# A change to a kernel

A Trainium2 kernel in Tile. Each change is traced through the code before it is run; then its result is given, and at the end why.

## The inputs

From the reference program:

~~~python
kernel_name = 'mk_seq_preln_d2_jaxref_r4_c1d18b'
~~~

The reference program's inputs, by name, type and shape:

~~~text
L0_attn_x: float32 [4, 1024, 256]
L0_attn_w_attn: float32 [256, 768]
L0_attn_b_attn: float32 [768]
L0_attn_w_proj: float32 [256, 256]
L0_attn_b_proj: float32 [256]
L0_ffn_router_w: float32 [256, 4]
L0_ffn_router_b: float32 [4]
L0_ffn_wq: float32 [4, 256, 256]
L0_ffn_bq: float32 [4, 256]
L0_ffn_wk: float32 [4, 256, 256]
L0_ffn_bk: float32 [4, 256]
L0_ffn_wv: float32 [4, 256, 256]
L0_ffn_bv: float32 [4, 256]
L0_ffn_wo: float32 [4, 256, 256]
L0_ffn_bo: float32 [4, 256]
L1_attn_Wq: float32 [256, 256]
L1_attn_Wk: float32 [256, 256]
L1_attn_Wv: float32 [256, 256]
L1_attn_Wo: float32 [256, 256]
L1_ffn_gate_w: float32 [256, 64]
L1_ffn_shared_gate_w: float32 [256, 1]
L1_ffn_shared_gate_up_w: float32 [256, 1024]
L1_ffn_shared_down_w: float32 [512, 256]
L1_ffn_expert_gate_up_w: float32 [64, 256, 256]
L1_ffn_expert_down_w: float32 [64, 128, 256]
~~~

## The kernel

This version passes the check below. Parts that the changes do not touch are left out, as marked.

~~~python
from contextlib import ExitStack
import numpy as np
import concourse.bass as bass
import concourse.tile as tile
from concourse import mybir
from concourse.masks import make_identity
from concourse._compat import with_exitstack
F32 = mybir.dt.float32
BF16 = mybir.dt.bfloat16
U32 = mybir.dt.uint32
I32 = mybir.dt.int32
AF = mybir.ActivationFunctionType
ALU = mybir.AluOpType
AX = mybir.AxisListType
PSUM = bass.MemoryType.PSUM
DRAM = bass.MemoryType.DRAM
P = 128
B, T, C = 4, 1024, 256
H, HD = 16, 16
VW = HD + 1
NG = 4
NT = T // P
NTOK = B * T
E0 = 4
E1, TOPK, CAP = 64, 8, 128
I1, IS = 128, 512
EPS = 1e-5
NEG = -1.0e12
# ... lines 29 to 44 stand in the diff
        nc = self.nc
        self.const = ctx.enter_context(tc.tile_pool(name="const", bufs=1))
# ... lines 47 to 52 stand in the diff
            t = self.xpool.tile([P, NT, C], F32, tag=f"x{b}", name=f"x{b}")
            queue = nc.scalar if b else nc.sync
            queue.dma_start(out=t, in_=ins["x"][b].rearrange("(i p) c -> p i c", p=P))
            self.x.append(t)
        self.ident = self.const.tile([P, P], F32, tag="ident", name="ident")
# ... lines 58 to 72 stand in the diff
            nc.vector.bn_stats(st, x[:, i, :])
            nc.vector.bn_aggr(mv[:, i, :], st)
        rstd = self.small.tile([P, NT], F32, tag="rstd", name="rstd")
        nc.vector.tensor_scalar(rstd, mv[:, :, 1], EPS, None, ALU.add)
        nc.scalar.activation(rstd, rstd, AF.Sqrt)
        nc.vector.reciprocal(rstd, rstd)
        shift = self.small.tile([P, NT], F32, tag="shift", name="shift")
        nc.vector.scalar_tensor_tensor(shift, mv[:, :, 0], -1.0, rstd, ALU.mult, ALU.mult)
        for i in range(NT):
            nc.gpsimd.tensor_scalar(
                rows[:, i, 0:C], x[:, i, :], rstd[:, i : i + 1], shift[:, i : i + 1],
                ALU.mult, ALU.add,
            )
        yield
        yield
        yield
        xnT = (pool or self.npool).tile([P, 2, T], F32, tag="xnT", name="xnT")
        for h in range(2):
            pt = ps.tile([P, 2, 4, P], F32, tag="s", name="pt")
            for q in range(4):
                for c in range(2):
                    nc.tensor.transpose(
                        pt[:, c, q, :], rows[:, 4 * h + q, c * P : (c + 1) * P], self.ident
                    )
            nc.scalar.copy(
                xnT[:, :, h * 512 : (h + 1) * 512], pt.rearrange("p c q t -> p c (q t)")
            )
            if h == 0:
                yield
        self.xnT_of[b] = xnT
    def open_attention(self, ctx):
        tc, nc = self.tc, self.nc
        self.ps = ctx.enter_context(tc.tile_pool(name="ps", bufs=2, space=PSUM))
        self.ps_m = ctx.enter_context(tc.tile_pool(name="ps_m", bufs=3, space=PSUM))
        self.ps_av = ctx.enter_context(tc.tile_pool(name="ps_av", bufs=1, space=PSUM))
        self.qk = ctx.enter_context(tc.tile_pool(name="qk", bufs=3))
        self.pp = ctx.enter_context(tc.tile_pool(name="pp", bufs=6))
        self.p2 = ctx.enter_context(tc.tile_pool(name="p2", bufs=2))
        held = ctx.enter_context(tc.tile_pool(name="held", bufs=1))
# ... lines 112 to 137 left out
    def project(self, w, g, xnT, name, n=NT):
        nc = self.nc
        pt = self.ps.tile([P, 2, 512], F32, tag="s", name=name)
# ... lines 141 to 151 left out
    def project_v(self, w, xnT, v, n=NT):
# ... lines 153 to 192 left out
        first = n if n <= 4 else (n + 1) // 2
        halves = [(0, first * P)] + ([(first * P, (n - first) * P)] if n > first else [])
# ... lines 195 to 211 left out
        q, half, _ = step
# ... lines 213 to 221 left out
        width = o["nq"] * P - self.exp_from(o, kt, causal)
# ... lines 223 to 229 left out
        masks, after = [], []
# ... lines 231 to 298 left out
        pm = self.ps_m.tile([P, 512], F32, tag="t", name="pm")
# ... lines 300 to 308 left out
        first = kt == u["kts"][0]
# ... lines 310 to 335 left out
        pt = self.ps_m.tile([P, 4, 4, 32], F32, tag="t", name="py")
# ... lines 337 to 351 left out
    def project_out(self, y, wo, give, n=NT):
# ... lines 353 to 375 left out
        def give(i, m, po):
            xs = self.x[b][:, i : i + m, :]
            self.nc.vector.tensor_tensor(xs, po, xs, ALU.add)
        return give
    def run_attention(self, jobs, causal):
        with self.tc.manual_schedule(engines={mybir.EngineType.PE}):
            self._run_attention(jobs, causal)
    def _run_attention(self, jobs, causal):
        units = [u for job in jobs for u in self.units_of(job, causal)]
        ahead, behind, starts = [], [], {}
# ... lines 386 to 395 left out
        def begin(name, u, parts, now=False):
# ... lines 397 to 400 left out
        def settle(parts):
            for _ in parts:
                pass
            if parts in running:
                running.remove(parts)
# ... lines 406 to 416 left out
                u["job"]["y"] = self.p2.tile([P, NT, C], F32, tag="y", name="y", bufs=1)
            yield from parts
        def make_qk(u):
            yield from u["job"]["make_qk"](u["job"], u["g"])
        def values(u):
            yield from u["job"]["values"](u["job"])
        def finish(u):
            for o in units:
# ... lines 425 to 433 stand in the diff
                continue
            if u["g"] == 0:
                at = max(u["first"] - 24, before)
                before = u["first"]
                starts.setdefault(at, []).append(("prepare", u, prepare))
            at = max(0, u["first"] - 6)
            if held[2:]:
                at = max(at, min(u["first"], held[-3] + lead))
# ... lines 442 to 444 left out
        for tick in range(len(ahead) + lead + 4):
# ... lines 446 to 464 left out
            while late and late[0][0] <= tick:
# ... lines 466 to 469 left out
                if kt == u["kts"][-1] and half == 1:
# ... lines 471 to 474 left out
                    if u["g"] == NG - 1 and u["last"]:
                        begin("finish", u, finish(u))
                        ended.append(u["finish"])
            if b is not None and len(b[0]["es"][b[1][0]]) == 2:
                late += [(tick + 2 + h, b[0], b[1][0], h) for h in range(2)]
            for _ in range((len(running) + 3) // 4):
# ... lines 481 to 489 stand in the diff
        return t
    def load_row(self, pool, name, src):
# ... lines 492 to 494 left out
    def layer0_attn(self):
        tc, nc, ins = self.tc, self.nc, self.ins
        wp, rp = self.w1, self.r1
# ... lines 498 to 507 left out
        kc = self.p2.tile([P, T], F32, tag="kc", name="kc")
        nc.sync.dma_start(out=kc, in_=ins["pos_rows"])
        self.ffn_constants()
        jobs = []
        for b in range(B):
# ... lines 513 to 533 left out
            def finish(job, b=b):
                yield from self.project_out(job["y"], wo, self.add_to_x(b))
                yield from self.route0(b)
            jobs.append(dict(n=NT, prepare=prepare, make_qk=make_qk, values=values, finish=finish))
        self.run_attention(jobs, causal=True)
# ... lines 539 to 550 stand in the diff
        nc.sync.dma_start(out=self.rw, in_=ins["r_w"].rearrange("(c p) e -> p c e", p=P))
        self.rb = rp.tile([P, E0], F32, tag="rb", name="rb")
        nc.sync.dma_start(out=self.rb, in_=ins["r_b"].to_broadcast([P, E0]))
        self.tie = rp.tile([P, E0, E0], F32, tag="tie", name="tie")
        nc.gpsimd.memset(self.tie, 1.0)
        nc.gpsimd.affine_select(
            self.tie, self.tie, pattern=[[1, E0], [-1, E0]], compare_op=ALU.is_gt, fill=0.0, base=0,
            channel_multiplier=0,
        )
        self.f_bq = rp.tile([P, E0, NG], F32, tag="bq", name="bq")
        self.f_bk = rp.tile([P, E0, NG], F32, tag="bk", name="bk")
        nc.sync.dma_start(out=self.f_bq, in_=ins["f_bq"])
# ... lines 563 to 587 stand in the diff
            self.base, pattern=[[T, E0]], base=0, channel_multiplier=0,
            allow_small_or_imprecise_dtypes=True,
        )
        self.tiles = rp.tile([1, NT], F32, tag="tiles", name="tiles")
        nc.gpsimd.iota(
            self.tiles, pattern=[[P, NT]], base=0, channel_multiplier=0,
            allow_small_or_imprecise_dtypes=True,
        )
        self.neg = rp.tile([P, 1], F32, tag="neg", name="neg")
# ... lines 597 to 603 stand in the diff
        yield
        pl = self.ps_m.tile([P, 512], F32, tag="t", name="pl")
        lg = pl[:, 0 : NT * E0].rearrange("p (i e) -> p i e", e=E0)
# ... lines 607 to 612 left out
        pr = sm.tile([P, NT, E0], F32, tag="pr", name="pr")
# ... lines 614 to 625 left out
        mem = sm.tile([P, NT, E0], F32, tag="mem", name="mem")
        nc.vector.tensor_scalar(mem, rank, 1.5, None, ALU.is_lt)
        counts = sm.tile([P, NT + 1, E0], F32, tag="counts", name="counts")
# ... lines 629 to 634 left out
        pc = self.ps_m.tile([P, 512], F32, tag="t", name="pc")
# ... lines 636 to 647 left out
        cnt = rp.tile([P, E0], F32, tag=f"cnt{b}", name="cnt")
# ... lines 649 to 655 left out
        at = sm.tile([P, NT, E0], F32, tag="at", name="at")
# ... lines 657 to 660 left out
        dest = rp.tile([P, NT, 2], U32, tag=f"dest{b}", name="dest")
# ... lines 662 to 669 left out
        sent = []
# ... lines 671 to 684 left out
    def softmax(self, out, logits, n):
        nc = self.nc
        m = self.small.tile([P, NT], F32, tag="sm_m", name="sm_m")
        nc.vector.tensor_reduce(m, logits, AX.X, ALU.max)
        nc.vector.tensor_tensor(out, logits, m.unsqueeze(2).to_broadcast([P, NT, n]), ALU.subtract)
        nc.scalar.activation(out, out, AF.Exp)
        nc.vector.tensor_reduce(m, out, AX.X, ALU.add)
        nc.vector.reciprocal(m, m)
        nc.vector.tensor_tensor(out, out, m.unsqueeze(2).to_broadcast([P, NT, n]), ALU.mult)
    def layer0_ffn(self):
        tc, nc, ins = self.tc, self.nc, self.ins
        nf = self.small.tile([1, E0], F32, tag="nf", name="nmax")
# ... lines 697 to 699 left out
        def load(e):
            wp = self.w1
            return dict(
                q=self.load_w(wp, "wq", ins["f_wq"][e], 512),
                k=self.load_w(wp, "wk", ins["f_wk"][e], 512),
                v=self.load_w(wp, "wv", ins["f_wv"][e], C),
                o=self.load_w(wp, "wo", ins["f_wo"][e], C),
            )
        w = load(0)
        for e in range(E0):
# ... lines 710 to 715 left out
            for n in tc.Switch(count, NT + 1):
                jobs = [self.expert0(b, e, n, w, bias) for b in range(B)]
# ... lines 718 to 722 left out
                else:
                    for job in jobs:
                        for _ in job.get("then", ()):
                            pass
            w = following
    def expert0(self, b, e, n, w, bias):
# ... lines 729 to 743 stand in the diff
            xT = self.npool.tile([P, 2, T], F32, tag="xnT", name="xT")
            for h in range((n + 3) // 4):
                m = min(4, n - 4 * h)
                pt = self.ps.tile([P, 2, 4, P], F32, tag="s", name="pt")
# ... lines 748 to 776 left out
        def give(i, m, po):
            os = self.pp.tile([P, 4, C], F32, tag="e", name="os")
            nc.vector.tensor_tensor(
                os[:, 0:m], po, bias.unsqueeze(1).to_broadcast([P, m, C]), ALU.add
            )
            r0 = e * T + i * P
            nc.gpsimd.dma_start(
                out=self.xc[b][r0 : r0 + m * P, :].rearrange("(i p) c -> p i c", p=P), in_=os[:, 0:m]
            )
# ... lines 786 to 789 left out
    def combine0(self, b):
# ... lines 791 to 793 left out
        got = []
# ... lines 795 to 801 left out
        for i in range(NT):
            g = self.got.tile([P, 2, C], F32, tag="g", name="g")
            for k in range(2):
                nc.gpsimd.indirect_dma_start(
                    out=g[:, k, :], out_offset=None, in_=self.xc[b][:, :],
                    in_offset=bass.IndirectOffsetOnAxis(ap=r["dest"][:, i, k : k + 1], axis=0),
# ... lines 808 to 810 left out
            if len(got) > 2:
                add()
        yield
        while got:
            add()
            yield
# ... lines 817 to 822 stand in the diff
            wo = self.load_w(self.w1, "wo", ins["b_wo"], C)
            wqs = self.load_w(self.w1, "wq", ins["b_wqs"], 512)
            wks = self.load_w(self.w1, "wk", ins["b_wks"], 512)
            cos = wp.tile([P, T], F32, tag="cos", name="cos")
            sin = wp.tile([P, T], F32, tag="sin", name="sin")
            one = wp.tile([P, 1], F32, tag="one", name="one")
# ... lines 829 to 831 left out
            jobs = []
            for b in range(B):
# ... lines 834 to 839 left out
                def make_qk(job, g):
# ... lines 841 to 844 left out
                    for a, w, ws in ((qa, wq, wqs), (ka, wk, wks)):
                        t = self.p2.tile([P, T], F32, tag="kc", name="rot")
# ... lines 847 to 853 left out
                        nc.vector.scalar_tensor_tensor(
                            t, pb, 0.25 if a is qa else 1.0, sin, ALU.mult, ALU.mult
                        )
                        nc.gpsimd.tensor_tensor(a, a, t, ALU.add)
                        yield
                jobs.append(dict(
# ... lines 860 to 1104 stand in the diff
    k.layer1_ffn()
def _strips(w):
    w = np.asarray(w)
    out = np.zeros((*w.shape[:-1], H, 32), w.dtype)
# ... lines 1109 to 1118 left out
def _constants():
    row = np.arange(P) % 32
    pos = np.arange(T, dtype=np.float32)
    pos_rows = np.zeros((P, T), np.float32)
    pos_rows[row == ROW_BIAS] = pos
    pos_rows[row == ROW_MAX] = 1.0
    half = HD // 2
    inv = np.float32(10000.0) ** (-np.arange(0, half, dtype=np.float32) * np.float32(2.0) / np.float32(HD))
    ang = pos[None, :] * inv.astype(np.float32)[:, None]
    cos_rows = np.zeros((P, T), np.float32)
    sin_rows = np.zeros((P, T), np.float32)
    for r in range(P):
        d = r % 32
        if d < HD:
            cos_rows[r] = np.cos(ang[d // 2])
            sin_rows[r] = np.sin(ang[d // 2]) * (1.0 if d % 2 else -1.0)
# ... lines 1135 to 1142 stand in the diff
    n = {k: np.asarray(v) for k, v in i.items()}
    bq, bk = (_strips(n["L0_ffn_b" + c]) for c in "qk")
    d = dict(
# ... lines 1146 to 1158 left out
        g_w=n["L1_ffn_gate_w"], sg_w=n["L1_ffn_shared_gate_w"], sgu_w=n["L1_ffn_shared_gate_up_w"],
# ... lines 1160 to 1167 left out
    ins = {
        k: nc.dram_tensor(f"in_{k}", a.shape, mybir.dt.from_np(a.dtype), kind="ExternalInput").ap()
        for k, a in arrays.items()
    }
# ... lines 1172 to 1181 left out
~~~

## The check

Each version is built for the chip and then run in the instruction-level simulator with its race detector on. The run must end, and the outputs must be finite and agree with the reference within bounds. A version can fail by a data race, a semaphore race, a deadlock, NaN or inf, wrong values, a read of memory that it has not written, or a refusal by the build. The simulator fills memory that was never written with NaN and refuses most reads of bytes that still belong to an earlier tile. Tile gives a tile its slot at its first write; tiles of one tag take their slots in the order in which the code first writes them, while other ready work may be reordered; a deadlock over slots is found when the kernel is built.

## Change 1, to the kernel above

~~~diff
--- before.py
+++ after.py
@@ -29,16 +29,9 @@
 ROW_BIAS = 16
 ROW_MAX = 17
 GAP = 4
-XW = C + E1
+XW = C + E1 + 1
 NROW = NTOK + CAP
-def interleave(a, b):
-    streams = [s for s in (a, b) if s is not None]
-    while streams:
-        for s in list(streams):
-            try:
-                next(s)
-            except StopIteration:
-                streams.remove(s)
+NSLOT = E1 * CAP
 class Kernel:
     def __init__(self, ctx, tc, ins, out):
         self.tc, self.nc, self.ins, self.out = tc, tc.nc, ins, out
@@ -47,6 +40,7 @@
         self.xpool = ctx.enter_context(tc.tile_pool(name="x", bufs=1))
         self.npool = ctx.enter_context(tc.tile_pool(name="xnT", bufs=2))
         self.small = ctx.enter_context(tc.tile_pool(name="small", bufs=2))
+        self.sent = []
         self.x = []
         self.xnT_of = {}
         for b in range(B):
@@ -58,15 +52,12 @@
         make_identity(nc, self.ident)
         self.ones = self.const.tile([1, P], F32, tag="ones", name="ones")
         nc.gpsimd.memset(self.ones, 1.0)
-    def layernorm(self, b, ps, rows, pool):
-        for _ in self.norm(b, ps, rows, pool):
-            pass
-        return self.xnT_of[b]
+        self.z = self.const.tile([P, NTOK // P], F32, tag="z", name="z")
     def norm(self, b, ps, rows=None, pool=None):
         nc = self.nc
         x = self.x[b]
         if rows is None:
-            rows = self.rows.tile([P, NT, C], F32, tag="rows", name="rows")
+            rows = self.new_rows()
         mv = self.small.tile([P, NT, 2], F32, tag="mv", name="mv")
         for i in range(NT):
             st = self.small.tile([P, 6], F32, tag="st", name="st")
@@ -425,9 +416,10 @@
                 if o["job"] is u["job"]:
                     settle(o["divide"])
             yield from u["job"]["finish"](u["job"])
-            yield from u["job"].get("then", ())
+            if "then" in u["job"]:
+                slow.append(u["job"]["then"])
         held = []
-        ended, divides = [], []
+        ended, divides, slow = [], [], []
         before = 0
         for u in units:
             if u["k"]:
@@ -481,9 +473,13 @@
                 parts = running.pop(0)
                 if next(parts, self) is not self:
                     running.append(parts)
+            if slow and next(slow[0], self) is self:
+                slow.pop(0)
         assert not late
         while running:
             settle(running[0])
+        for parts in slow:
+            settle(parts)
     def load_w(self, pool, name, src, width):
         t = pool.tile([P, 2, width], F32, tag=name, name=name)
         self.nc.sync.dma_start(out=t, in_=src.rearrange("(c p) n -> p c n", p=P))
@@ -539,12 +535,13 @@
     def open_ffn(self, ctx):
         tc = self.tc
         self.r1 = ctx.enter_context(tc.tile_pool(name="r1", bufs=1))
-        self.rows = ctx.enter_context(tc.tile_pool(name="rows", bufs=2))
         self.got = ctx.enter_context(tc.tile_pool(name="got", bufs=3))
         self.w1 = ctx.enter_context(tc.tile_pool(name="w1", bufs=2))
         dram = ctx.enter_context(tc.tile_pool(name="d1", bufs=1, space=DRAM))
         self.xc = [dram.tile([E0 * T, C], F32, tag=f"xc{b}", name=f"xc{b}") for b in range(B)]
         self.routed = {}
+    def new_rows(self, width=C):
+        return self.rows.tile([P, NT, width], F32, tag="rows", name="rows")
     def ffn_constants(self):
         nc, ins, rp, fp = self.nc, self.ins, self.r1, self.f1
         self.rw = rp.tile([P, 2, E0], F32, tag="rw", name="rw")
@@ -563,25 +560,26 @@
         nc.sync.dma_start(out=self.f_bk, in_=ins["f_bk"])
         nc.vector.tensor_scalar(self.f_bq, self.f_bq, 0.5, None, ALU.mult)
         self.n_of = rp.tile([1, B, E0], F32, tag="n_of", name="n_of")
-        zeros = fp.tile([P, C], F32, tag="zeros", name="zeros")
-        nc.gpsimd.memset(zeros, 0.0)
+        empty = fp.tile([P, XW], F32, tag="empty", name="empty")
+        nc.gpsimd.memset(empty, 0.0)
+        nc.gpsimd.iota(
+            empty[:, XW - 1 : XW], pattern=[[0, 1]], base=NTOK, channel_multiplier=1,
+            allow_small_or_imprecise_dtypes=True,
+        )
+        zeros = empty[:, 0:C]
         for b in range(B):
             nc.sync.dma_start(
                 out=self.xc[b].rearrange("(i p) c -> p i c", p=P),
                 in_=zeros.unsqueeze(1).to_broadcast([P, E0 * NT, C]),
             )
-        self.before = rp.tile([P, P], F32, tag="before", name="before")
-        nc.gpsimd.memset(self.before, 1.0)
+        nc.sync.dma_start(
+            out=self.xs[0:NSLOT, :].rearrange("(e p) c -> p e c", p=P),
+            in_=empty.unsqueeze(1).to_broadcast([P, E1, XW]),
+        )
+        nc.sync.dma_start(out=self.out[NTOK:NROW, :], in_=zeros)
         nc.gpsimd.affine_select(
             self.before, self.before, pattern=[[1, P]], compare_op=ALU.is_gt, fill=0.0, base=0,
             channel_multiplier=-1,
-        )
-        self.allones = rp.tile([P, P], F32, tag="allones", name="allones")
-        nc.gpsimd.memset(self.allones, 1.0)
-        self.place = fp.tile([P, T], F32, tag="place", name="place")
-        nc.gpsimd.iota(
-            self.place, pattern=[[1, T]], base=0, channel_multiplier=0,
-            allow_small_or_imprecise_dtypes=True,
         )
         self.base = rp.tile([P, E0], F32, tag="base", name="base")
         nc.gpsimd.iota(
@@ -597,7 +595,7 @@
         nc.sync.dma_start(out=self.neg, in_=ins["neg_rows"])
     def route0(self, b):
         nc, rp, sm = self.nc, self.r1, self.small
-        rows = self.rows.tile([P, NT, C], F32, tag="rows", name="rows")
+        rows = self.new_rows()
         yield from self.norm(b, self.ps, rows)
         xnT = self.xnT_of[b]
         yield
@@ -729,15 +727,18 @@
         nc = self.nc
         cnt = self.routed[b]["cnt"]
         def prepare(job):
-            rows = self.rows.tile([P, NT, C], F32, tag="rows", name="xr")
+            rows = self.new_rows()
             nc.sync.dma_start(
                 out=rows[:, 0:n],
                 in_=self.xc[b][e * T : e * T + n * P, :].rearrange("(i p) c -> p i c", p=P),
             )
             kc = self.p2.tile([P, T], F32, tag="kc", name="kc")
+            nc.gpsimd.iota(
+                kc[:, 0 : n * P], pattern=[[1, n * P]], base=0, channel_multiplier=0,
+                allow_small_or_imprecise_dtypes=True,
+            )
             nc.vector.tensor_scalar(
-                kc[:, 0 : n * P], self.place[:, 0 : n * P], cnt[:, e : e + 1], self.neg,
-                ALU.is_ge, ALU.mult,
+                kc[:, 0 : n * P], kc[:, 0 : n * P], cnt[:, e : e + 1], self.neg, ALU.is_ge, ALU.mult
             )
             job["kc"] = kc
             yield
@@ -817,6 +818,7 @@
     def layer1_attn(self):
         tc, nc, ins = self.tc, self.nc, self.ins
         with tc.tile_pool(name="w2", bufs=1) as wp:
+            self.rows = wp
             wq = self.load_w(self.w1, "wq", ins["b_wq"], 512)
             wk = self.load_w(self.w1, "wk", ins["b_wk"], 512)
             wv = self.load_w(self.w1, "wv", ins["b_wv"], C)
@@ -860,245 +862,318 @@
                     n=NT, prepare=prepare, make_qk=make_qk, values=values,
                     finish=lambda job, b=b: self.project_out(job["y"], wo, self.add_to_x(b)),
                 ))
+                if b < B - 1:
+                    jobs[b]["then"] = self.route1(b, self.ps, self.ps_m, self.temporary)
             jobs[B - 1]["needs"] = self.combine0(B - 1)
             self.run_attention(jobs, causal=True)
+    def open_moe(self, ctx):
+        tc, nc, ins = self.tc, self.nc, self.ins
+        wp = self.moe = ctx.enter_context(tc.tile_pool(name="m1", bufs=1))
+        dram = ctx.enter_context(tc.tile_pool(name="dm", bufs=1, space=DRAM))
+        self.xs = dram.tile([NSLOT + P, XW], F32, tag="xs", name="xs")
+        self.xn_d = [dram.tile([P, 2, T], F32, tag=f"xn{b}", name=f"xn{b}") for b in range(B - 1)]
+        self.gw = wp.tile([P, 2, E1 + 1], F32, tag="gw", name="gw")
+        nc.sync.dma_start(
+            out=self.gw[:, :, 0:E1], in_=ins["g_w"].rearrange("(c p) e -> p c e", p=P)
+        )
+        nc.sync.dma_start(
+            out=self.gw[:, :, E1 : E1 + 1], in_=ins["sg_w"].rearrange("(c p) e -> p c e", p=P)
+        )
+        self.before = wp.tile([P, P], F32, tag="before", name="before")
+        nc.gpsimd.memset(self.before, 1.0)
+        nc.gpsimd.affine_select(
+            self.before, self.before, pattern=[[1, P]], compare_op=ALU.is_gt, fill=0.0, base=0,
+            channel_multiplier=-1,
+        )
+        self.allones = wp.tile([P, P], F32, tag="allones", name="allones")
+        nc.gpsimd.memset(self.allones, 1.0)
+        self.first = wp.tile([P, E1], F32, tag="first", name="first")
+        nc.gpsimd.iota(
+            self.first, pattern=[[CAP, E1]], base=1, channel_multiplier=0,
+            allow_small_or_imprecise_dtypes=True,
+        )
+        self.none = wp.tile([P, 1], F32, tag="none", name="none")
+        nc.gpsimd.iota(
+            self.none, pattern=[[0, 1]], base=NSLOT + 1, channel_multiplier=1,
+            allow_small_or_imprecise_dtypes=True,
+        )
+        self.counts = wp.tile([P, NT + 1, E1], F32, tag="counts", name="counts")
+        nc.vector.memset(self.counts[:, NT, :], 0.0)
+    def temporary(self, name):
+        return self.got.tile([P, 2, C], F32, tag="g", name=name).rearrange(
+            "p k c -> p (k c)"
+        ).rearrange("p (i e) -> p i e", e=E1)
+    def route1(self, b, ps, pm, temporary):
+        nc, sm = self.nc, self.small
+        rows = self.new_rows(XW)
+        yield from self.norm(b, ps, rows)
+        xnT = self.xnT_of[b]
+        nc.gpsimd.iota(
+            rows[:, :, XW - 1], pattern=[[P, NT]], base=b * T, channel_multiplier=1,
+            allow_small_or_imprecise_dtypes=True,
+        )
+        yield
+        if b < B - 1:
+            nc.sync.dma_start(out=self.xn_d[b], in_=xnT)
+        yield
+        pr = temporary("pr")
+        for h in range(2):
+            pl = pm.tile([P, 512], F32, tag="t", name="pl")
+            lg = pl[:, 0 : 4 * (E1 + 1)].rearrange("p (i e) -> p i e", e=E1 + 1)
+            for q in range(4):
+                i = 4 * h + q
+                for c in range(2):
+                    nc.tensor.matmul(
+                        lg[:, q, :], lhsT=xnT[:, c, i * P : (i + 1) * P], rhs=self.gw[:, c, :],
+                        start=(c == 0), stop=(c == 1),
+                    )
+            nc.vector.tensor_copy(pr[:, 4 * h : 4 * h + 4, :], lg[:, :, 0:E1])
+            nc.vector.tensor_copy(self.z[:, b * NT + 4 * h : b * NT + 4 * h + 4], lg[:, :, E1])
+            yield
+        yield
+        m = sm.tile([P, NT], F32, tag="sm_m", name="sm_m")
+        wide = [P, NT, E1]
+        nc.vector.tensor_reduce(m, pr, AX.X, ALU.max)
+        nc.vector.tensor_tensor(pr, pr, m.unsqueeze(2).to_broadcast(wide), ALU.subtract)
+        nc.scalar.activation(pr, pr, AF.Exp)
+        yield
+        yield
+        nc.vector.tensor_reduce(m, pr, AX.X, ALU.add)
+        nc.vector.reciprocal(m, m)
+        nc.vector.tensor_tensor(pr, pr, m.unsqueeze(2).to_broadcast(wide), ALU.mult)
+        yield
+        mem = temporary("mem")
+        v8 = sm.tile([P, NT, TOPK], F32, tag="v8", name="v8")
+        for i in range(NT):
+            nc.vector.max(v8[:, i, :], pr[:, i, :])
+            nc.vector.match_replace(mem[:, i, :], v8[:, i, :], pr[:, i, :], -1.0)
+            if i % 4 == 3:
+                yield
+        nc.vector.tensor_scalar(mem, mem, 0.0, None, ALU.is_lt)
+        counts = self.counts
+        nc.gpsimd.tensor_copy(counts[:, 0, :], counts[:, NT, :])
+        for i in range(NT):
+            nc.gpsimd.tensor_tensor(counts[:, i + 1, :], counts[:, i, :], mem[:, i, :], ALU.add)
+        total = sm.tile([P, NT], F32, tag="total", name="total")
+        nc.vector.tensor_reduce(total, v8, AX.X, ALU.add)
+        nc.vector.reciprocal(total, total)
+        nc.vector.tensor_tensor(pr, pr, mem, ALU.mult)
+        yield
+        nc.vector.tensor_tensor(
+            rows[:, :, C : C + E1], pr, total.unsqueeze(2).to_broadcast(wide), ALU.mult
+        )
+        yield
+        yield
+        pc = pm.tile([P, 512], F32, tag="t", name="pc")
+        nc.tensor.matmul(
+            pc, lhsT=self.before, rhs=mem.rearrange("p i e -> p (i e)"), start=True, stop=False
+        )
+        nc.tensor.matmul(
+            pc, lhsT=self.allones, rhs=counts[:, 0:NT, :].rearrange("p i e -> p (i e)"),
+            start=False, stop=True,
+        )
+        pce = pc.rearrange("p (i e) -> p i e", e=E1)
+        nc.vector.scalar_tensor_tensor(mem, pce, float(CAP), mem, ALU.is_lt, ALU.mult)
+        slot = temporary("slot")
+        nc.vector.tensor_tensor(slot, pce, self.first.unsqueeze(1).to_broadcast(wide), ALU.add)
+        nc.vector.tensor_tensor(slot, slot, mem, ALU.mult)
+        yield
+        s8 = sm.tile([P, NT, TOPK], F32, tag="s8", name="s8")
+        for i in range(NT):
+            nc.vector.max(s8[:, i, :], slot[:, i, :])
+        lost = sm.tile([P, NT, TOPK], F32, tag="lost", name="lost")
+        nc.vector.tensor_scalar(lost, s8, 0.5, self.none, ALU.is_lt, ALU.mult)
+        nc.vector.tensor_tensor(lost, lost, s8, ALU.add)
+        dest = sm.tile([P, NT, TOPK], U32, tag="dest", name="dest")
+        nc.vector.tensor_scalar(dest, lost, -1.0, None, ALU.add)
+        yield
+        yield
+        for i in range(NT):
+            for k in range(TOPK):
+                d = nc.gpsimd.indirect_dma_start(
+                    out=self.xs[:, :],
+                    out_offset=bass.IndirectOffsetOnAxis(ap=dest[:, i, k : k + 1], axis=0),
+                    in_=rows[:, i, :], in_offset=None,
+                )
+                for o in self.sent:
+                    self.tc.declare_no_dep(
+                        d.ins, o.ins, reason="a slot is one token's; the rows behind are never read"
+                    )
+                self.sent.append(d)
+                if k % 4 == 3:
+                    yield
+    def shared_half(self, b, h, xnT, os_pool, give):
+        nc, p2, ps = self.nc, self.p3, self.ps3
+        xs = xnT[:, :, h * 512 : (h + 1) * 512]
+        act = p2.tile([P, IS // P, 512], F32, tag="act", name="act")
+        for f in range(IS // P):
+            pgu = ps.tile([P, 2, 512], F32, tag="s", name="pgu")
+            for k in range(2):
+                for c in range(2):
+                    nc.tensor.matmul(
+                        pgu[:, k, :],
+                        lhsT=self.sgu[:, c, k * IS + f * P : k * IS + (f + 1) * P],
+                        rhs=xs[:, c, :],
+                        start=(c == 0),
+                        stop=(c == 1),
+                    )
+            sl = p2.tile([P, 512], F32, tag="sl", name="sl")
+            nc.scalar.activation(sl, pgu[:, 0, :], AF.Silu)
+            nc.vector.tensor_tensor(act[:, f, :], sl, pgu[:, 1, :], ALU.mult)
+            yield
+        yield
+        po = ps.tile([P, 4, C], F32, tag="s", name="po3")
+        os = p2.tile([P, 4, C], F32, tag="os", name="os")
+        for q in range(4):
+            for f in range(IS // P):
+                nc.tensor.matmul(
+                    po[:, q, :], lhsT=act[:, f, q * P : (q + 1) * P],
+                    rhs=self.sdw[:, f, :], start=(f == 0), stop=(f == IS // P - 1),
+                )
+        give(b, h, po, os)
+        yield
     def layer1_ffn(self):
         tc, nc, ins, out = self.tc, self.nc, self.ins, self.out
         with ExitStack() as ctx:
-            ps = ctx.enter_context(tc.tile_pool(name="ps3", bufs=2, space=PSUM))
-            psb = ctx.enter_context(tc.tile_pool(name="ps3b", bufs=1, space=PSUM))
+            ps = self.ps3 = ctx.enter_context(tc.tile_pool(name="ps3", bufs=2, space=PSUM))
+            pm = ctx.enter_context(tc.tile_pool(name="ps3m", bufs=4, space=PSUM))
             wp = ctx.enter_context(tc.tile_pool(name="w3", bufs=1))
-            ep = ctx.enter_context(tc.tile_pool(name="e3", bufs=4))
-            p2 = ctx.enter_context(tc.tile_pool(name="p3", bufs=2))
+            ep = ctx.enter_context(tc.tile_pool(name="e3", bufs=6))
+            p2 = self.p3 = ctx.enter_context(tc.tile_pool(name="p3", bufs=2))
             p4 = ctx.enter_context(tc.tile_pool(name="p4", bufs=4))
-            rp = ctx.enter_context(tc.tile_pool(name="r3", bufs=1))
-            xp = ctx.enter_context(tc.tile_pool(name="xnT3", bufs=B))
-            dp = ctx.enter_context(tc.tile_pool(name="d3", bufs=1, space=DRAM))
-            xd = dp.tile([NROW, XW], F32, tag="xd", name="xd")
-            gw = self.load_w(wp, "gw", ins["g_w"], E1)
-            sgw = self.load_w(wp, "sgw", ins["sg_w"], 1)
-            sgu = self.load_w(wp, "sgu", ins["sgu_w"], 2 * IS)
-            sdw = wp.tile([P, IS // P, C], F32, tag="sdw", name="sdw")
+            xp = ctx.enter_context(tc.tile_pool(name="xnT3", bufs=2))
+            sgu = self.sgu = wp.tile([P, 2, 2 * IS], F32, tag="sgu", name="sgu")
+            nc.sync.dma_start(out=sgu, in_=ins["sgu_w"].rearrange("(c p) n -> p c n", p=P))
+            sdw = self.sdw = wp.tile([P, IS // P, C], F32, tag="sdw", name="sdw")
             nc.sync.dma_start(out=sdw, in_=ins["sd_w"].rearrange("(f p) c -> p f c", p=P))
-            before = wp.tile([P, P], F32, tag="before", name="before")
-            nc.gpsimd.memset(before, 1.0)
-            nc.gpsimd.affine_select(
-                before, before, pattern=[[1, P]], compare_op=ALU.is_gt, fill=0.0, base=0,
-                channel_multiplier=-1,
-            )
-            allones = wp.tile([P, P], F32, tag="allones", name="allones")
-            nc.gpsimd.memset(allones, 1.0)
-            slots = wp.tile([P, P], F32, tag="slots", name="slots")
-            nc.gpsimd.iota(
-                slots, pattern=[[1, P]], base=1, channel_multiplier=0,
-                allow_small_or_imprecise_dtypes=True,
-            )
-            parts = wp.tile([P, NTOK // P, 3], BF16, tag="parts", name="parts")
-            nc.gpsimd.memset(parts, 1.0)
-            nc.gpsimd.iota(
-                parts[:, :, 0], pattern=[[P, NTOK // P]], base=0, channel_multiplier=0,
-                allow_small_or_imprecise_dtypes=True,
-            )
-            nc.gpsimd.iota(
-                parts[:, :, 1], pattern=[[0, NTOK // P]], base=0, channel_multiplier=1,
-                allow_small_or_imprecise_dtypes=True,
-            )
-            comb = wp.tile([3, 2], F32, tag="comb", name="comb")
-            nc.sync.dma_start(out=comb, in_=ins["comb"])
-            spare = wp.tile([P, 1], F32, tag="spare", name="spare")
-            nc.gpsimd.iota(
-                spare, pattern=[[0, 1]], base=NTOK, channel_multiplier=1,
-                allow_small_or_imprecise_dtypes=True,
-            )
-            nspare = wp.tile([P, 1], F32, tag="nspare", name="nspare")
-            nc.vector.tensor_scalar(nspare, spare, -1.0, None, ALU.mult)
-            zeros = wp.tile([P, XW], F32, tag="zeros", name="zeros")
-            nc.vector.memset(zeros, 0.0)
-            nc.sync.dma_start(out=xd[NTOK:NROW, :], in_=zeros)
-            nc.sync.dma_start(out=out[NTOK:NROW, :], in_=zeros[:, 0:C])
-            weights = {}
-            def load(e):
+            self.rows = wp
+            sig = wp.tile([P, NTOK // P], F32, tag="sig", name="sig")
+            def half(b, h):
+                r0 = b * T + h * 512
+                return out[r0 : r0 + 512, :].rearrange("(q p) c -> p q c", p=P)
+            def gated(b, h, po, os):
+                for q in range(4):
+                    k = b * NT + 4 * h + q
+                    nc.vector.scalar_tensor_tensor(
+                        os[:, q, :], po[:, q, :], sig[:, k : k + 1], self.x[b][:, 4 * h + q, :],
+                        ALU.mult, ALU.add,
+                    )
+                nc.sync.dma_start(out=half(b, h), in_=os)
+            def added(b, h, po, os):
+                k = b * NT + 4 * h
+                nc.vector.tensor_tensor(
+                    os, po, sig[:, k : k + 4].unsqueeze(2).to_broadcast([P, 4, C]), ALU.mult
+                )
+                nc.gpsimd.dma_start(out=half(b, h), in_=os, accum_op=ALU.add)
+            early = [(0, 0), (0, 1), (1, 0), (1, 1), (2, 0)]
+            later = [(2, 1), (3, 0), (3, 1)]
+            def shared(halves, give):
+                for b, h in halves:
+                    if b not in ready:
+                        if b < B - 1:
+                            ready[b] = xp.tile([P, 2, T], F32, tag="xnT", name="xnT")
+                            nc.sync.dma_start(out=ready[b], in_=self.xn_d[b])
+                        else:
+                            ready[b] = self.xnT_of[b]
+                        k = b * NT
+                        nc.scalar.activation(
+                            sig[:, k : k + NT], self.z[:, k : k + NT], AF.Sigmoid
+                        )
+                    yield from self.shared_half(b, h, ready[b], p2, give)
+            weights, tokens = {}, {}
+            def load_weights(e):
                 gu = ep.tile([P, 2, 2 * I1], F32, tag="gu", name="gu")
                 nc.sync.dma_start(out=gu, in_=ins["e_gu"][e].rearrange("(c p) f -> p c f", p=P))
                 dn = ep.tile([P, C], F32, tag="dn", name="dn")
                 nc.sync.dma_start(out=dn, in_=ins["e_dn"][e])
                 weights[e] = gu, dn
-            slot_of, xnTs = [], []
-            count = rp.tile([P, E1], F32, tag="count0", name="count0")
-            nc.vector.memset(count, 0.0)
-            psg = psb.tile([P, 512], F32, tag="psg", name="psg")
-            for b in range(B):
-                rows = p2.tile([P, NT, XW], F32, tag="rows", name="rows")
-                xnT = self.layernorm(b, ps, rows, xp)
-                xnTs.append(xnT)
-                pl = ps.tile([P, NT, E1], F32, tag="a", name="pl3")
-                for i in range(NT):
-                    xt = [xnT[:, c, i * P : (i + 1) * P] for c in range(2)]
-                    for c in range(2):
-                        nc.tensor.matmul(
-                            pl[:, i, :], lhsT=xt[c], rhs=gw[:, c, :], start=(c == 0), stop=(c == 1)
-                        )
-                    for c in range(2):
-                        k = b * NT + i
-                        nc.tensor.matmul(
-                            psg[:, k : k + 1], lhsT=xt[c], rhs=sgw[:, c, :],
-                            start=(c == 0), stop=(c == 1),
-                        )
-                pr = p2.tile([P, NT, E1], F32, tag="pr", name="pr3")
-                self.softmax(pr, pl, E1)
-                mem = p2.tile([P, NT, E1], F32, tag="mem", name="mem3")
-                v8 = p2.tile([P, NT, TOPK], F32, tag="v8", name="v8")
-                for i in range(NT):
-                    nc.vector.max(v8[:, i, :], pr[:, i, :])
-                    nc.vector.match_replace(mem[:, i, :], v8[:, i, :], pr[:, i, :], -1.0)
-                nc.vector.tensor_scalar(mem, mem, 0.0, None, ALU.is_lt)
-                total = self.small.tile([P, NT], F32, tag="total", name="total")
-                nc.vector.tensor_reduce(total, v8, AX.X, ALU.add)
-                nc.vector.reciprocal(total, total)
-                nc.vector.tensor_tensor(pr, pr, mem, ALU.mult)
-                nc.vector.tensor_tensor(
-                    rows[:, :, C:XW], pr, total.unsqueeze(2).to_broadcast([P, NT, E1]), ALU.mult
-                )
-                nc.sync.dma_start(
-                    out=xd[b * T : (b + 1) * T, :].rearrange("(i p) c -> p i c", p=P), in_=rows
-                )
-                counts = p2.tile([P, NT, E1], F32, tag="counts", name="counts")
-                for i in range(NT):
-                    nc.gpsimd.tensor_copy(counts[:, i, :], count)
-                    after = rp.tile([P, E1], F32, tag=f"count{(i + 1) % 2}", name="count")
-                    nc.gpsimd.tensor_tensor(after, count, mem[:, i, :], ALU.add)
-                    count = after
-                pc = ps.tile([P, NT, E1], F32, tag="a", name="pc")
-                pcf, memf, cntf = (t.rearrange("p i e -> p (i e)") for t in (pc, mem, counts))
-                nc.tensor.matmul(pcf, lhsT=before, rhs=memf, start=True, stop=False)
-                nc.tensor.matmul(pcf, lhsT=allones, rhs=cntf, start=False, stop=True)
-                so = rp.tile([P, NT, E1], F32, tag=f"so{b}", name="so")
-                nc.vector.scalar_tensor_tensor(so, pc, 1.0, mem, ALU.add, ALU.mult)
-                slot_of.append(so)
-            sig = wp.tile([P, NTOK // P], F32, tag="sig", name="sig")
-            nc.scalar.activation(sig, psg[:, 0 : NTOK // P], AF.Sigmoid)
-            def shared():
-                for b in range(B):
-                    for h in range(2):
-                        xs = xnTs[b][:, :, h * 512 : (h + 1) * 512]
-                        act = p2.tile([P, IS // P, 512], F32, tag="act", name="act")
-                        for f in range(IS // P):
-                            pgu = ps.tile([P, 2, 512], F32, tag="s", name="pgu")
-                            for k in range(2):
-                                for c in range(2):
-                                    nc.tensor.matmul(
-                                        pgu[:, k, :],
-                                        lhsT=sgu[:, c, k * IS + f * P : k * IS + (f + 1) * P],
-                                        rhs=xs[:, c, :],
-                                        start=(c == 0),
-                                        stop=(c == 1),
-                                    )
-                            sl = p2.tile([P, 512], F32, tag="sl", name="sl")
-                            nc.scalar.activation(sl, pgu[:, 0, :], AF.Silu)
-                            nc.vector.tensor_tensor(act[:, f, :], sl, pgu[:, 1, :], ALU.mult)
-                            yield
-                        po = ps.tile([P, 4, C], F32, tag="s", name="po3")
-                        os = p2.tile([P, 4, C], F32, tag="os", name="os")
-                        for q in range(4):
-                            i = 4 * h + q
-                            for f in range(IS // P):
-                                nc.tensor.matmul(
-                                    po[:, q, :], lhsT=act[:, f, q * P : (q + 1) * P],
-                                    rhs=sdw[:, f, :], start=(f == 0), stop=(f == IS // P - 1),
-                                )
-                            k = b * NT + i
-                            nc.vector.scalar_tensor_tensor(
-                                os[:, q, :], po[:, q, :], sig[:, k : k + 1], self.x[b][:, i, :],
-                                ALU.mult, ALU.add,
-                            )
-                        r0 = b * T + h * 512
-                        nc.sync.dma_start(
-                            out=out[r0 : r0 + 512, :].rearrange("(q p) c -> p q c", p=P), in_=os
-                        )
-                        yield
-            index = {}
-            def find(quad):
-                pi = ps.tile([P, 512], F32, tag="a", name="pi")
-                for k in range(NTOK // P):
-                    b, i = divmod(k, NT)
-                    hot = p4.tile([P, 4, P], BF16, tag="hot", name="hot")
-                    nc.vector.tensor_tensor(
-                        hot,
-                        slots.unsqueeze(1).to_broadcast([P, 4, P]),
-                        slot_of[b][:, i, 4 * quad : 4 * quad + 4].unsqueeze(2).to_broadcast([P, 4, P]),
-                        ALU.is_equal,
+            def load_tokens(e):
+                xg = ep.tile([P, XW], F32, tag="xg", name="xg")
+                nc.sync.dma_start(out=xg, in_=self.xs[e * CAP : (e + 1) * CAP, :])
+                tokens[e] = xg
+            def expert(e):
+                gu, dn = weights.pop(e)
+                xg = tokens.pop(e)
+                pt = pm.tile([P, 512], F32, tag="t", name="pt3")
+                for c in range(2):
+                    nc.tensor.transpose(
+                        pt[:, c * P : (c + 1) * P], xg[:, c * P : (c + 1) * P], self.ident
                     )
+                xT = p4.tile([P, 2 * P], F32, tag="xT", name="xT")
+                nc.scalar.copy(xT, pt[:, 0 : 2 * P])
+                idx = p4.tile([P, 1], U32, tag="idx", name="idx")
+                nc.vector.tensor_copy(idx, xg[:, XW - 1 : XW])
+                yield
+                ph = pm.tile([P, 512], F32, tag="t", name="ph")
+                for c in range(2):
                     nc.tensor.matmul(
-                        pi[0:3, :], lhsT=parts[:, k, :], rhs=hot.rearrange("p e s -> p (e s)"),
-                        start=(k == 0), stop=(k == NTOK // P - 1),
+                        ph[:, 0 : 2 * I1], lhsT=xT[:, c * P : (c + 1) * P], rhs=gu[:, c, :],
+                        start=(c == 0), stop=(c == 1),
                     )
-                    if k % 2:
-                        yield
-                found = p2.tile([3, 512], F32, tag="found", name="found")
-                nc.scalar.copy(found, pi[0:3, :])
-                pn = ps.tile([P, 512], F32, tag="a", name="pn")
+                sl = p4.tile([P, I1], F32, tag="sle", name="sle")
+                nc.scalar.activation(sl, ph[:, 0:I1], AF.Silu)
+                ac = p4.tile([P, I1], F32, tag="ace", name="ace")
+                nc.vector.tensor_tensor(ac, sl, ph[:, I1 : 2 * I1], ALU.mult)
+                yield
+                pa = pm.tile([P, 512], F32, tag="t", name="pa3")
+                nc.tensor.transpose(pa[:, 0:P], ac, self.ident)
+                aT = p4.tile([P, P], F32, tag="aT", name="aT")
+                nc.scalar.copy(aT, pa[:, 0:P])
+                yield
+                po = pm.tile([P, 512], F32, tag="t", name="poe")
+                nc.tensor.matmul(po[:, 0:C], lhsT=aT, rhs=dn, start=True, stop=True)
+                ye = p4.tile([P, C], F32, tag="ye", name="ye")
+                nc.vector.tensor_scalar(ye, po[:, 0:C], xg[:, C + e : C + e + 1], None, ALU.mult)
+                nc.gpsimd.indirect_dma_start(
+                    out=out[:, :], out_offset=bass.IndirectOffsetOnAxis(ap=idx[:, 0:1], axis=0),
+                    in_=ye, in_offset=None, compute_op=ALU.add,
+                )
+                yield
+            ready = {}
+            with tc.manual_schedule(engines={mybir.EngineType.PE}):
+                for b, h in later:
+                    nc.sync.dma_start(out=half(b, h), in_=self.x[b][:, 4 * h : 4 * h + 4, :])
+                def temporary(name):
+                    return p2.tile([P, NT, E1], F32, tag=name, name=name)
                 for e in range(4):
-                    nc.tensor.matmul(
-                        pn[:, 2 * e : 2 * e + 2], lhsT=found[:, e * P : (e + 1) * P], rhs=comb,
-                        start=True, stop=True,
-                    )
-                num = p2.tile([P, 4, 2], F32, tag="num", name="num")
-                nc.vector.tensor_copy(num, pn[:, 0:8].rearrange("p (e n) -> p e n", n=2))
-                nf = p2.tile([P, 4], F32, tag="nf", name="nf")
-                nc.vector.scalar_tensor_tensor(
-                    nf, num[:, :, 1], nspare, num[:, :, 0], ALU.mult, ALU.add
-                )
-                idx = p2.tile([P, 4], U32, tag="idx", name="idx")
-                nc.vector.tensor_scalar(idx, nf, spare, None, ALU.add)
-                index[quad] = idx
-                for e in range(4 * quad, 4 * quad + 4):
-                    load(e)
-                yield
-            def experts(quad):
-                for k in range(4):
-                    e = 4 * quad + k
-                    gu, dn = weights.pop(e)
-                    at = index[quad][:, k : k + 1]
-                    xg = p4.tile([P, XW], F32, tag="xg", name="xg")
-                    nc.gpsimd.indirect_dma_start(
-                        out=xg, out_offset=None, in_=xd[:, :],
-                        in_offset=bass.IndirectOffsetOnAxis(ap=at, axis=0),
-                    )
-                    pt = ps.tile([P, 2, P], F32, tag="a", name="pt3")
-                    for c in range(2):
-                        nc.tensor.transpose(pt[:, c, :], xg[:, c * P : (c + 1) * P], self.ident)
-                    xT = p2.tile([P, 2, P], F32, tag="xT", name="xT")
-                    nc.scalar.copy(xT, pt)
-                    ph = ps.tile([P, 2, P], F32, tag="a", name="ph")
-                    for f in range(2):
-                        for c in range(2):
-                            nc.tensor.matmul(
-                                ph[:, f, :], lhsT=gu[:, c, f * I1 : (f + 1) * I1], rhs=xT[:, c, :],
-                                start=(c == 0), stop=(c == 1),
-                            )
-                    sl = p2.tile([P, P], F32, tag="sle", name="sle")
-                    nc.scalar.activation(sl, ph[:, 0, :], AF.Silu)
-                    ac = p2.tile([P, P], F32, tag="ace", name="ace")
-                    nc.vector.tensor_tensor(ac, sl, ph[:, 1, :], ALU.mult)
-                    po = ps.tile([P, C], F32, tag="a", name="poe")
-                    nc.tensor.matmul(po, lhsT=ac, rhs=dn, start=True, stop=True)
-                    ye = p4.tile([P, C], F32, tag="ye", name="ye")
-                    nc.vector.tensor_scalar(ye, po, xg[:, C + e : C + e + 1], None, ALU.mult)
-                    nc.gpsimd.indirect_dma_start(
-                        out=out[:, :], out_offset=bass.IndirectOffsetOnAxis(ap=at, axis=0),
-                        in_=ye, in_offset=None, compute_op=ALU.add,
-                    )
-                    yield
-            interleave(shared(), find(0))
-            for quad in range(E1 // 4):
-                interleave(experts(quad), find(quad + 1) if quad + 1 < E1 // 4 else None)
+                    load_weights(e)
+                streams = [
+                    shared(early, gated), self.route1(B - 1, ps, pm, temporary),
+                ]
+                while streams:
+                    for parts in list(streams):
+                        if next(parts, self) is self:
+                            streams.remove(parts)
+                for e in range(2):
+                    load_tokens(e)
+                rest = shared(later, added)
+                live = []
+                for step in range(E1 + 3):
+                    if step + 4 < E1:
+                        load_weights(step + 4)
+                    if step + 2 < E1:
+                        load_tokens(step + 2)
+                    if step % 3 == 0:
+                        next(rest, None)
+                    if step < E1:
+                        live.append(expert(step))
+                    for parts in live:
+                        next(parts)
+                    if step >= 3:
+                        live.pop(0)
+                for _ in rest:
+                    pass
 @with_exitstack
 def tile_kernel(ctx, tc, ins, out):
     k = Kernel(ctx, tc, ins, out)
+    k.open_moe(ctx)
     with ExitStack() as att:
         k.open_attention(att)
         k.open_ffn(att)
-        with tc.tile_pool(name="f1", bufs=1) as k.f1:
+        with (
+            tc.tile_pool(name="f1", bufs=1) as k.f1,
+            tc.tile_pool(name="rows", bufs=2) as k.rows,
+        ):
             k.layer0_attn()
             k.layer0_ffn()
         k.layer1_attn()
@@ -1135,8 +1210,7 @@
     cos_rows[row == ROW_MAX] = 1.0
     one_rows = (row == ROW_MAX).astype(np.float32)[:, None]
     neg_rows = (row == ROW_BIAS).astype(np.float32)[:, None] * np.float32(NEG)
-    comb = np.array([[1, 0], [1, 0], [0, 1]], np.float32)
-    return dict(pos_rows=pos_rows, cos_rows=cos_rows, sin_rows=sin_rows, one_rows=one_rows, neg_rows=neg_rows, comb=comb)
+    return dict(pos_rows=pos_rows, cos_rows=cos_rows, sin_rows=sin_rows, one_rows=one_rows, neg_rows=neg_rows)
 def _layout(i):
     wa, ba = np.asarray(i["L0_attn_w_attn"]), np.asarray(i["L0_attn_b_attn"])
     slopes = np.float32(2.0) ** (np.float32(-8.0 / H) * np.arange(1, H + 1, dtype=np.float32))
~~~

### Trace

1. Hunks in order.
- `XW` becomes 256+64+1 = 321, `NSLOT` = 8192; `interleave` and `layernorm` go; new `self.sent`, const tile `z` [128,32], `new_rows`.
- `_run_attention`: `then` generators move to a list `slow`, stepped once per tick.
- `open_ffn`: pool `rows` leaves.
- `ffn_constants`: new tile `empty` fills `xc`, `xs` and `out[NTOK:NROW]`. The allocation and memset of `before`, `allones` and `place` go; the `affine_select` on `before` stays.
- `expert0`: `kc` gets its own iota.
- `layer1_attn`: `self.rows = wp` (bufs=1); `route1` runs as `then` for b = 0..2.
- New `open_moe`: pool `m1`, DRAM `xs`, `xn_d`.
- New `route1` (tags `g`, `s`, `t`, scatter into `xs`), `shared_half`, and a rewritten `layer1_ffn`.
- `tile_kernel`: `open_moe` comes first, `rows` sits beside `f1`; `comb` goes.

2. Is `before` written before the leftover select? `open_moe` runs first: memset 1.0, then select. A second identical select keeps 1 where column > partition and fills 0 elsewhere, so the result is unchanged. `route0` sees the same mask.

3. PSUM in `layer1_ffn`: tag `s` is at most 4 KiB = 2 banks, times 2 = 4. Tag `t` is 1 bank times 4 = 4. The total is 8 of 8. `lg[:, q, :]` covers 4×65 = 260 columns of one bank. The groups run q by q, each closed at c=1 before the next `start`, so cleared bits harm no open sum.

4. SBUF per partition, against about 208 KiB = 212992 bytes.
- `layer1_ffn`: x 32768, npool 16384, const 1152, m1 about 4130, w3 8192+4096+10272+128, e3 6×(2048+1024+1284) = 26136, p3 2×(8192+2048+4096+3×2048) = 40960, p4 about 14400, xnT3 16384. That is about 175 KiB with `small`, so it fits.
- Attention scope: layer 0 gains about 3.1 KiB of `m1` net of the moved masks, plus 260 bytes, and loses `place` (4096). Layer 1 loses `rows` 16384 and gains 10272. The totals cannot be formed, but neither grows.

5. Tag `g` (pool `got`, bufs=3) holds `pr`, `mem` and `slot`, each 2×256 = 8×64 elements. All three belong to one `route1`. `pr` is last read by the write to `rows[:, :, C : C + E1]`, which needs no further `g` slot. `slow` steps only `slow[0]`, so two routes never interleave.

Could `combine0` deadlock against them? `combine0(3)` holds up to three `g` tiles across yields: `if len(got) > 2: add()`, then `yield`, then `while got: add(); yield`. If `route1(0)` writes `pr` in that window, the write waits on an `add` traced later on VectorE. VectorE is not manually scheduled, so Tile may issue that `add` first. Where `needs` is consumed (lines 406 to 416) is left out.

6. Tag `rows` in `w2`, bufs=1. `route1(b)` holds it until its 64 scatters finish. A later attention `norm` calls `new_rows()` and takes the same slot. Jobs have n=8 and run many ticks each, while `route1` has about 40 yields: 5 in `norm`, about 17 in routing, 16 in scatters. `route1(0)` starts at job 0's finish. `prepare` starts 24 ticks before a job's first unit, so job 1 is already prepared.

If job 2's `norm` writes `rows` while `route1(0)` is open, its PE transposes wait on the slot. The slot's release waits on `pc` matmuls traced later on the manually ordered PE, which would be a cycle. Job 2's prepare comes near the end of job 1. The tick count per job is in lines left out. With 16 heads over 8 causal tiles it plausibly exceeds 40+24, but the printed lines do not fix it. The same holds for `xnT` in npool (bufs=2) and for `then` of `expert0`.

7. Does moving `then` into `slow` lose work? `for parts in slow: settle(parts)` drains it at the end. `finish` traces `project_out` wholly before the append, so `route1` reads the updated `x[b]`.

8. `counts`: `memset(self.counts[:, NT, :], 0.0)` seeds it. Each b copies row 8 into row 0 and then accumulates. The order b = 0,1,2 comes from `slow`, with 3 in `layer1_ffn`. `pc` = earlier partitions in the tile plus all earlier tiles, which is the rank. Rank < 128 keeps the token, matching the old match of `slots` 1..128 against rank+1.

9. Indices. `slot` = rank + 1 + 128e, masked. The top 8 give kept slots or 0. `lost` maps 0 to 8193+p. `dest` = value−1 gives 0..8191 for kept slots (e=63, rank 127 → 8191) and 8192..8319 for lost ones, inside `[NSLOT + P]` = 8320 rows. Each DMA has distinct indices per partition. The Trainium skill, "DMA: Bandwidth & Descriptors", requires exactly that of a scatter.

10. Are all 321 columns of `rows` written before the scatter? `norm` writes 0:256, the gate multiply 256:320, and the iota column 320 with b·1024 + 128i + p. All are covered. `load_tokens(e)` reads only rows below 8192, all filled from `empty`. An empty slot carries index 4096+p, zero features and zero gate, and adds 0 into the zeroed spare rows of `out`.

11. Scatter ordering. `declare_no_dep` removes the edge between each pair of the 256 scatters. Kept slots are disjoint across tokens. The rows 8192+p are not: two dropped picks on one partition write the same row with no edge between them. The mean load is 4096×8/64 = 512 per expert against a cap of 128, so about three quarters of picks are dropped. Such overlapping writes are therefore certain, already within b=0 or b=1.

The rows are never read, so values are safe. Whether the race detector honours the declaration, the Trainium skill does not say. Line 670 `sent = []` in `route0` suggests a similar use, but its body is left out, and nothing printed shows overlap there.

Does `load_tokens` still wait on every scatter? No declaration touches that read or the fill from `empty`, so Tile's tracked edges remain, provided it keeps all unordered writers.

12. Slots in the expert loop. Weights for `step+4` are traced at the start of a step, while experts step−3..step+3 still hold `dn`. `dn(e)` is last read in stage 4, at step e+3. With bufs=6, `dn(s+4)` needs the slot of `dn(s−2)`, which is read at step s+1. The load sits on the Sync queue, which is not manual, and the PE matmul for s−2 does not depend on it. `xg(s+2)` needs `xg(s−4)`, finished at step s−1. `idx` (bufs=4) for e waits on the scatter of e−4, traced earlier. Each `t` tile is consumed within its stage. No cycle forms.

13. Output. The early halves are written by `gated` before the scatters. The later halves get x first, then `added` with `accum_op` on GpSimd, which is the legal queue. Accumulating DMAs on `out` carry no declaration and stay tracked. `sig` for b=3 is traced after `route1(3)` has written `z`. `ready[2]` reuses the slot of `ready[0]`, whose reads are done. Every VectorE op has at most one PSUM tensor input. The `ph` matmul yields tokens × 256, and transposing `ac` gives the correct `lhsT`.

14. Weighing. No wrong value, unwritten read or space overflow was found. The slot cycles of steps 5 and 6 are possible only and rest on lines left out. The one certain hazard is step 11: unordered DMA writes to the same rows `xs[8192+p]`, with the ordering removed by `declare_no_dep`. It occurs during layer-1 attention on any schedule. A pass needs the detector to accept the declared exemption. The forecast is a data race on `xs`.

Verdict before the run: it fails with a data race (chance of passing: 42 in 100).

### Result

The version failed with a data race.

~~~text
RaceCondition: Single-core race (core 0)
WRITE(xs_88) without proper synchronization with prior op WRITE(xs_88) that updates DMASW4_49 to 416, but this WRITE only waited on DMASW4_49 >= 400. Both are SDMA packets (numbered per (queue, engine) ring, over the whole run, in the order their producers registered them): prior is packet #196 on SWDGE queue 0 (qPoolDynamic) engine 12; current is packet #197 on SWDGE queue 0 (qPoolDynamic) engine 12: same ring (engine 12), but no packet from #196 up to (not including) #197 carries DMB or WB, and a bit on the later packet itself orders nothing before it. Remedy: DMB or WB on the earlier packet [cut]
Prior Instruction I-159972 :  PL DMACopy wait:S[DMASW4_49]>=400 out=[dt.float32@xs_88_set:[[321, 8320], [1, 321]]] in=[dt.float32@rows_159031_set+1605:[[2568, 128], [1, 321]], dt.uint32@dest_159574_set+44:[[64, 128], [1, 1]], R[Pool_last_index_159970]] queue=qPoolDynamic mode=Copy oob_is_err=True cce_op=AluOpType.bypass single_packet=False ant_dge_precooked=False  update:S[DMASW4_49]+=16
Current Instruction I-159975 :  PL DMACopy wait:S[DMASW5_49]>=400 out=[dt.float32@xs_88_set:[[321, 8320], [1, 321]]] in=[dt.float32@rows_159031_set+1605:[[2568, 128], [1, 321]], dt.uint32@dest_159574_set+45:[[64, 128], [1, 1]], R[Pool_last_index_159973]] queue=qPoolDynamic mode=Copy oob_is_err=True cce_op=AluOpType.bypass single_packet=False ant_dge_precooked=False  update:S[DMASW5_49]+=16
~~~

## Trying a fix

Step 11 found it: `dest_159574_set+44` and `+45` are i=5, k=4 and k=5, and `rows_159031_set+1605` is 5×321. Both packets write `xs_88` unordered, which `declare_no_dep` permits. A repair must give every dropped pick its own row, making that declaration true.

~~~diff
--- before.py
+++ after.py
@@ -871,5 +871,5 @@
         wp = self.moe = ctx.enter_context(tc.tile_pool(name="m1", bufs=1))
         dram = ctx.enter_context(tc.tile_pool(name="dm", bufs=1, space=DRAM))
-        self.xs = dram.tile([NSLOT + P, XW], F32, tag="xs", name="xs")
+        self.xs = dram.tile([NSLOT + NTOK * TOPK, XW], F32, tag="xs", name="xs")
         self.xn_d = [dram.tile([P, 2, T], F32, tag=f"xn{b}", name=f"xn{b}") for b in range(B - 1)]
         self.gw = wp.tile([P, 2, E1 + 1], F32, tag="gw", name="gw")
@@ -891,9 +891,4 @@
         nc.gpsimd.iota(
             self.first, pattern=[[CAP, E1]], base=1, channel_multiplier=0,
-            allow_small_or_imprecise_dtypes=True,
-        )
-        self.none = wp.tile([P, 1], F32, tag="none", name="none")
-        nc.gpsimd.iota(
-            self.none, pattern=[[0, 1]], base=NSLOT + 1, channel_multiplier=1,
             allow_small_or_imprecise_dtypes=True,
         )
@@ -983,5 +978,10 @@
             nc.vector.max(s8[:, i, :], slot[:, i, :])
         lost = sm.tile([P, NT, TOPK], F32, tag="lost", name="lost")
-        nc.vector.tensor_scalar(lost, s8, 0.5, self.none, ALU.is_lt, ALU.mult)
+        nc.gpsimd.iota(
+            lost.rearrange("p i k -> p (i k)"), pattern=[[P, NT * TOPK]],
+            base=NSLOT + 1 + b * T * TOPK, channel_multiplier=1,
+            allow_small_or_imprecise_dtypes=True,
+        )
+        nc.vector.scalar_tensor_tensor(lost, s8, 0.5, lost, ALU.is_lt, ALU.mult)
         nc.vector.tensor_tensor(lost, lost, s8, ALU.add)
         dest = sm.tile([P, NT, TOPK], U32, tag="dest", name="dest")
~~~

A dropped pick now goes to row 8192 + 8192b + 128(8i + k) + p, at most 40959, exact in F32, so no two scatters share a row. SBUF does not grow; `xs` in DRAM grows to 40960×1284 bytes, about 52.6 MB. The remaining risks are a limit on that size, a reader of `xs` that misses some of the 256 undeclared-order writers, and a fault in the expert phase not reached before. A pass is more likely than not. Chance of passing: 70 in 100.

The patched version passed the check.

The run confirms that separate rows for dropped picks end the race while `declare_no_dep` stays; the patched version was not run on a chip. The patch cures the fault and adds no order between scatters. It gives up DRAM, as `xs` grows from 8320 to 40960 rows, and writes `lost` with an iota in each `route1` where one iota for `none` served all four. The forecast's "SBUF does not grow" holds, since the tile `none` goes. The try's "must" is too strong: leaving out the `declare_no_dep` calls would let Tile order the scatters by waits, at the price of the freedom that the change wanted.

## Why change 1 failed

The deciding rule is in the message: overlapping writes by two DMAs need a wait or barrier between them, even on one ring. The Trainium skill, "DMA: Bandwidth & Descriptors", agrees that one engine and queue do not order two DMAs' writes.

Before the change layer 1 scattered no token rows into expert slots: a plain DMA per `b` wrote its own rows of `xd`, and the experts gathered from them.

By the code only the checker objects: `load_tokens` reads rows below 8192, so either writer may win (chip not run).

The trace in hindsight. Step 11 decided it, and its count holds: 32768 picks against 8192 slots.

Step 6 is false in "5 in `norm`": `norm` has 4 yields; with 16 in routing and 16 in scatters, `route1` has 36. Step 1 is false in giving `place` a memset: the fill that goes is an iota. Step 4's "neither grows" does not hold for layer 0: it leaves out `z` (128 bytes) and the tags `v8`, `s8`, `lost` and `dest` new to `small` (4 × 256 × 2 = 2048 bytes), and with `small` open throughout, layer 0 gains about 1.4 KiB by the printed lines (parts of `route0` are left out), which the build accepted.

The result settles step 11's doubt: the detector gives declared pairs no exemption when their writes overlap. Steps 5 and 6 rested on left-out lines. The build found no slot cycle, and the patched version keeps those pools and their bufs. Its simulator pass also supports step 11's assumption that `load_tokens` waits on all scatters.

To carry over. When `declare_no_dep` separates indirect scatters into one tensor, compute the index range of every case, dropped or overflow picks included, and confirm that no two of those DMAs can name the same row, even a row that is never read, unless something else orders them.
